# A change to a kernel

A Trainium2 kernel in raw Bass. Each change is traced through the code before it is run; then its result is given, and at the end why.

## The inputs

From the reference program:

~~~python
kernel_name = 'mk_adj_preln_d1_adj_r2_2ffb13'
_drawn_inputs = setup_inputs
def setup_inputs(seed: int=0):
    np.random.seed(seed)
    _w = jnp.asarray
    def _rec_inputs():
        import jax
        import jax.numpy as jnp
        _gk = jax.random.key(seed)
        x = -0.0001538 + 1 * jax.random.normal(jax.random.fold_in(_gk, 1), (64, 128, 384), jnp.float32)
        _a = jax.random.bernoulli(jax.random.fold_in(_gk, 2), 0.125, (64, 128, 128))
        _af = _a.astype(jnp.float32)
        _af = _af * jax.random.uniform(jax.random.fold_in(_gk, 3), (64, 128, 128), jnp.float32, 0.05, 0.999992)
        adj = _af
        return (x, adj)
    x, adj = _rec_inputs()
    def _L0_gnn_setup():
        import jax, jax.numpy as jnp
        import numpy as np
        B, N, D, H = (8, 512, 384, 12)
        HD = D // H
        def _split_heads(x):
            b, n, _ = x.shape
            return x.reshape(b, n, H, HD).transpose(0, 2, 1, 3)
        key = jax.random.key(seed)
        ks = jax.random.split(key, 10)
        input_graph = jax.random.normal(ks[0], (B, N, D), dtype=jnp.float32)
        u = jax.random.uniform(ks[1], (B, N, N), dtype=jnp.float32)
        keep = jax.random.uniform(ks[2], (B, N, N)) < 0.15
        adj = jnp.where(keep, u, 0.0)
        s = 1.0 / np.sqrt(D)
        Wq = jax.random.normal(ks[3], (D, D), dtype=jnp.float32) * s
        bq = jnp.zeros((D,), dtype=jnp.float32)
        Wk = jax.random.normal(ks[4], (D, D), dtype=jnp.float32) * s
        bk = jnp.zeros((D,), dtype=jnp.float32)
        Wv = jax.random.normal(ks[5], (D, D), dtype=jnp.float32) * s
        bv = jnp.zeros((D,), dtype=jnp.float32)
        beta = jnp.asarray(0.1, dtype=jnp.float32)
        return {'input_graph': input_graph, 'adj': adj, 'Wq': Wq, 'bq': bq, 'Wk': Wk, 'bk': bk, 'Wv': Wv, 'bv': bv, 'beta': beta}
    _L0_gnn_all = _L0_gnn_setup()
    _L0_gnn_in = {k: v for k, v in _L0_gnn_all.items() if k in ('Wq', 'bq', 'Wk', 'bk', 'Wv', 'bv', 'beta')}
    del _L0_gnn_all
    return {'x': x, 'adj': adj, 'L0_gnn_Wq': _L0_gnn_in['Wq'], 'L0_gnn_bq': _L0_gnn_in['bq'], 'L0_gnn_Wk': _L0_gnn_in['Wk'], 'L0_gnn_bk': _L0_gnn_in['bk'], 'L0_gnn_Wv': _L0_gnn_in['Wv'], 'L0_gnn_bv': _L0_gnn_in['bv'], 'L0_gnn_beta': _L0_gnn_in['beta']}
def setup_inputs(seed=0):
    import zlib
    import numpy as np
    out = dict(_drawn_inputs(seed))
    spreads = {'L0_gnn_bq': (0.0, 0.8), 'L0_gnn_bk': (0.0, 0.8), 'L0_gnn_bv': (0.0, 0.1)}
    factors = {}
    for name, (base, spread) in spreads.items():
        noise = np.random.default_rng([zlib.crc32(name.encode()), seed]).standard_normal(out[name].shape)
        drawn = base * np.exp(spread * noise) if base else spread * noise
        out[name] = jnp.asarray(drawn.astype(out[name].dtype))
    for name, factor in factors.items():
        out[name] = (out[name] * factor).astype(out[name].dtype)
    return out
~~~

## The kernel

This version passes the check below. Parts that the changes do not touch are left out, as marked.

~~~python
from contextlib import ExitStack
import concourse.bass as bass
from concourse import mybir
F32 = mybir.dt.float32
F32R = mybir.dt.float32r
ALU = mybir.AluOpType
ACT = mybir.ActivationFunctionType
HEADS = 12
GROUP = 4
EPS = 1e-5
MASKED = -9.0e15
LARGEST = 3.4028234663852886e38
TURN = -1.0
MASK_ORDER = [1, 0, 2, 3]
RING = 8
LOADS = [[0], [1], [2, 3], []]
QK_UNITS = 6
STRETCH_1 = [[(0, 0, 7)], [(1, 4, 9), (2, 0, 2)], [(3, 0, 7)], [(4, 5, 9), (5, 0, 3)]]
STRETCH_2 = [[(0, 7, 9), (1, 0, 4)], [(2, 2, 9)], [(3, 7, 9), (4, 0, 5)], [(5, 3, 9)]]
STORE_1 = [[], [1], [], [4]]
STORE_2 = [[0], [], [3], []]
STORE_0 = [[], [], [2], []]
STORE_V = [[], [], [], [5]]
WARM = [8, 2, 2, 3, 7]
SPLIT_ORDER = [0, 1, 2, 3, 4, 6, 5, 7, 8]
def gnn_attention(nc, x, adj, wq, bq, wk, bk, wv, bv, beta, out):
    B, N, D = x.shape
    HD = D // HEADS
    P = 128
    KC = D // P
    HC = P // HD
    NG = B // GROUP
    SCALE = float(HD) ** -0.5
    assert N == P and D % P == 0 and P % HD == 0 and KC == 3 and HC == 4 and NG == 16
    FIRST_LOOP, LAST_LOOP = 2, NG - 5
    FIRST_F = B - GROUP - 2
    x_v = x.rearrange("(g s) t d -> t g s d", s=GROUP)
    adj_v = adj.rearrange("(g s) q k -> q g s k", s=GROUP)
    with ExitStack() as ctx:
        def sb(name, shape, dt=F32):
            return ctx.enter_context(nc.sbuf_tensor(name, shape, dt))
        def pb(name, shape):
            return ctx.enter_context(nc.psum_tensor(name, shape, F32))
        def sem(name):
            return ctx.enter_context(nc.semaphore(name))
# ... lines 46 to 63 left out
        RUN = 2 * KC * HD
        xhat_blocks = sb("xhat_blocks", [P, 2 * HC * RUN])
        xhat_rows = nc.dram_tensor("xhat_rows", [2, P, HC * RUN], F32, kind="Internal").ap()
# ... lines 67 to 75 left out
        FOUR = HC * HD
        probs_blocks = sb("probs_blocks", [P, HC * FOUR])
        probs_rows = nc.dram_tensor("probs_rows", [2, P, HC * FOUR], F32, kind="Internal").ap()
        probs_moved = sb("probs_moved", [P, 2, HC * FOUR])
        v = sb("v", [P, 2, D])
        negmax = sb("negmax", [P, 2, HEADS])
        rowsum = sb("rowsum", [P, 2, HEADS])
        rinv = sb("rinv", [P, GROUP, HEADS])
        probsT = sb("probsT", [P, KC, HC * N])
        outT = sb("outT", [P, D])
        SIX = 2 * KC * HD
        out_blocks = sb("out_blocks", [P, HC * SIX])
        out_rows = nc.dram_tensor("out_rows", [2, P, HC * SIX], F32, kind="Internal").ap()
        later = w_raw.rearrange("p k n -> p (k n)")
        out_moved = later[:, 0:2 * HC * SIX].rearrange("p (i n) -> p i n", i=2)
        y = later[:, 2 * HC * SIX:2 * HC * SIX + GROUP * D].rearrange("p (i n) -> p i n", i=GROUP)
        S_ps = pb("S_ps", [P, HC, 512])
# ... lines 93 to 95 left out
        outT_ps = PT_ps[:, 1, 0:D]
        out_ps = PT_ps[:, 1, 0:D]
        w_loaded, const_loaded = [sem(f"w_loaded{c}") for c in range(3)], sem("const_loaded")
        ident_zeroed, ident_ready = sem("ident_zeroed"), sem("ident_ready")
# ... lines 100 to 105 left out
        adj_loaded = [sem(f"adj_loaded{i}") for i in range(2)]
        bn6_ready, stats_ready, eps_added, rstd_ready = sem("bn6_ready"), sem("stats_ready"), sem("eps_added"), sem("rstd_ready")
        xhat_ready, hT_in_psum = sem("xhat_ready"), sem("hT_in_psum")
        rows_written = [sem(f"rows_written{i}") for i in range(2)]
        blocks_moved, hT_ready = [sem(f"blocks_moved{i}") for i in range(2)], sem("hT_ready")
        h_hi_stored, h_lo_stored = sem("h_hi_stored"), sem("h_lo_stored")
        qk_in_psum = sem("qk_in_psum")
        qk_stored_act, qk_stored_dve = sem("qk_stored_act"), sem("qk_stored_dve")
        mask_ready, bias_ready = sem("mask_ready"), sem("bias_ready")
        v_in_psum, v_stored = sem("v_in_psum"), sem("v_stored")
        scores_in_psum, mask_begun = sem("scores_in_psum"), sem("mask_begun")
        masked_one, masked_two, masked = sem("masked_one"), sem("masked_two"), sem("masked")
        probs_ready = [sem(f"probs_ready{m}") for m in range(KC)]
        probs_rows_written, probs_blocks_moved = sem("probs_rows_written"), [sem(f"probs_blocks_moved{i}") for i in range(2)]
        pT_in_psum = [sem(f"pT_in_psum{m}") for m in range(KC)]
        pT_stored = [sem(f"pT_stored{m}") for m in range(KC)]
        pv_done, outT_stored, out_in_psum = sem("pv_done"), sem("outT_stored"), sem("out_in_psum")
        out_rows_written, out_blocks_moved = sem("out_rows_written"), [sem(f"out_blocks_moved{i}") for i in range(2)]
        rinv_ready, normalised, y_ready = sem("rinv_ready"), sem("normalised"), sem("y_ready")
        third_pv, third_outT, third_out = sem("third_pv"), [sem(f"third_outT{m}") for m in range(KC)], sem("third_out")
        third_normalised, third_ready = sem("third_normalised"), sem("third_ready")
        out_written = [sem(f"out_written{i}") for i in range(GROUP)]
        class Slot:
            def __init__(self, i, off, s):
                self.i, self.off, self.s = i, off, s
                self.static = isinstance(i, int)
                n = 2 * i + off if self.static else FIRST_LOOP
                self.X = n < FIRST_LOOP
                self.M = FIRST_LOOP <= n <= NG - 2
                self.T = self.X or self.M
                self.P = 0 <= n <= NG - 1
                self.A = 1 <= n <= NG
                self.E = 0 <= 4 * (n - 1) + s - 1 < B
                self.O = 0 <= 4 * (n - 1) + s - 2 < B
                self.F = self.static and n >= NG
                self.L = self.O and not self.E
                self.R = self.E and not self.F
                self.Q = self.A and self.P and not (n == NG - 1 and s == GROUP - 1)
                self.W = self.O and not self.F
                first_f = n == NG and s == 0
                self.moved = [2] * (not self.F and 4 * (n - 1) + s - 4 >= 0) + [2, 1] * first_f
                self.turned = [0] * (self.F and self.O and not self.L)
                self.between = self.A or s == GROUP - 1
                self.scores_first = self.A and self.P and s > 0
                self.par = off % 2
# ... lines 151 to 154 left out
                if self.static and not self.T:
                    self.t = B
                self.norms, self.stats = [self.count(2)], [self.count(2) + 1]
                if self.static:
                    if n == -1:
                        self.norms, self.stats = [], [GROUP] if s == GROUP - 1 else []
                    elif n == 0:
                        self.norms, self.stats = [self.t], [self.t + 1] + [12] * (s == GROUP - 1)
                    elif n == 1:
                        self.norms, self.stats = [8 + s, 12 + s], [9 + s, 13 + s] if s < GROUP - 1 else [16]
                    self.norms, self.stats = [q for q in self.norms if q < B], [q for q in self.stats if q < B]
            def count(self, d):
                return 8 * self.i + (4 * (self.off + d) + self.s)
            def groups(self, d):
                return 2 * self.i + (self.off + d)
            def pairs(self, d):
                return self.i + ((self.off + d) // 2 + 1)
            def units(self, u):
                return 12 * self.i + (QK_UNITS * self.off + u)
            def stored_act(self, u):
                return 10 * self.i + (5 * self.off + max(u + 1, 0))
            def stored_dve(self):
                return 2 * self.i + self.off
            def moved_before(self):
                return 4 * self.i + (2 * (self.off - 1) + (self.s - 1) // 2)
            def ring(self, d, s):
                half, low = (self.off + d) // 2, (self.off + d) % 2
                return ((self.i + half) % (RING // 2)) * (2 * GROUP * D) + (low * GROUP + s) * D
            def written(self, d):
                return 2 * self.i + (self.off - 1 + (self.s - 2 - d) // GROUP)
            def pairs_written(self):
                return 4 * self.i + (2 * (self.off - 1) + (self.s - 2) // 2)
            def place(self, q):
                if self.static:
                    return q % (2 * GROUP), q % (RING * GROUP) * D
                if q is self.norms[0]:
                    return self.par * GROUP + self.s, self.ring(2, self.s)
                s = self.s + 1
                return (self.par * GROUP + s) % (2 * GROUP), self.ring(2, s) if s < GROUP else self.ring(3, 0)
        def order(q):
            if isinstance(q, int) and 2 <= q // GROUP <= 3:
                return 2 * GROUP + 2 * (q % GROUP) + q // GROUP - 2
            return q
        def outT_last(m):
            return S_ps[:, m, 0:N]
        def pT_bank(z, m):
            if z.F:
                return (PT_ps[:, 0, :], G_ps[:, 0, :], G_ps[:, 1, :])[m]
            return PT_ps[:, m - 1, :]
        def transposed(z, m):
            return z.e + 1 - (B - GROUP - 1 if m == 0 else 0)
        def loads(g):
            return 64 * (g // 2) if g % 2 == 0 else 64 * (g // 2) + 16
        def started(count):
            return not isinstance(count, int) or count > 0
        def blocks_of(tile, s):
            pair = tile[:, s // 2 * HC * RUN:(s // 2 + 1) * HC * RUN]
            return pair.rearrange("p (c s k e) -> p s c k e", c=HC, s=2, k=KC)[:, s % 2, :, :, :]
        def hT_bank(z):
            return S_ps[:, 0 if z.A else z.s, 0:D]
        def hT_of(z):
            return hT[:, z.s % 2, :] if z.M else hT_bank(z)
        def all_slots(body):
            for n in range(-1, NG + 1):
                for s in range(GROUP):
                    body(Slot(n // 2, n % 2, s))
            for s in range(2):
                body(Slot((NG + 1) // 2, (NG + 1) % 2, s))
        def slots(eng, body):
            for n in range(-1, FIRST_LOOP):
                for s in range(GROUP):
                    body(Slot(n // 2, n % 2, s))
            with eng.Fori(FIRST_LOOP // 2, (LAST_LOOP + 1) // 2) as i:
                for off in range(2):
                    for s in range(GROUP):
                        body(Slot(i, off, s))
            for n in range(LAST_LOOP + 1, NG + 1):
                for s in range(GROUP):
                    body(Slot(n // 2, n % 2, s))
            for s in range(2):
                body(Slot((NG + 1) // 2, (NG + 1) % 2, s))
        block = ctx.enter_context(nc.Block())
        @block.sync
        def _(sp):
            def load_first(q):
                sp.dma_start(x_ring[:, q * D:(q + 1) * D], x[q, :, :]).then_inc(x_first[q], 16)
            def load_weights(c, w, first, last, landed):
                sp.dma_start(w_raw[:, :, c * D + first:c * D + last], w.rearrange("(k p) n -> p k n", p=P)[:, :, first:last]).then_inc(landed, 16)
# ... lines 243 to 247 left out
            with nc.allow_non_contiguous_dma(reason="bias columns, once"):
                sp.dma_start(bq_raw[:, :], bq.rearrange("(m p) -> p m", p=P)).then_inc(const_loaded, 16)
                sp.dma_start(bk_col[:, :], bk.rearrange("(m p) -> p m", p=P)).then_inc(const_loaded, 16)
            sp.dma_start(bv_rows[:, :], bv.rearrange("(a n) -> a n", a=1).broadcast_to([P, D])).then_inc(const_loaded, 16)
            sp.dma_start(beta_col[:, :], beta.rearrange("(a n) -> a n", a=1).broadcast_to([P, 1])).then_inc(const_loaded, 16)
            load_weights(1, wk, 0, D, w_loaded[1])
            sp.dma_start(x_ring[:, (GROUP + 1) * D:2 * GROUP * D].rearrange("p (s d) -> p s d", s=GROUP - 1), x_v[:, 1, 1:, :]).then_inc(x_loaded[1], 16)
            load_weights(2, wv, 0, D, w_loaded[2])
            def write_rows(pair):
                sp.dma_start(xhat_rows[pair, :, :], xhat_blocks[:, pair * HC * RUN:(pair + 1) * HC * RUN]).then_inc(rows_written[pair], 16)
            def read_blocks(pair):
                at = pair * HC * RUN
                for c in range(HC):
                    came = xhat_rows[pair, :, c * RUN:(c + 1) * RUN].rearrange("(r p) n -> p r n", r=HC)
                    goes = xhat_moved[c * HD:(c + 1) * HD, at:at + HC * RUN].rearrange("p (r n) -> p r n", r=HC)
                    sp.dma_start(goes, came).then_inc(blocks_moved[pair], 16)
            def load_ahead(z):
                if z.T and z.s == 1:
                    if started(z.groups(0)):
                        sp.wait_ge(bias_ready, z.count(0) - 1)
                    sp.dma_start(adj_in[(z.par + 1) % 2][:, :, :],
                                 adj_v[:, bass.ds(z.groups(1), 1), :, :].rearrange("q g s k -> q (g s) k")).then_inc(adj_loaded[(z.par + 1) % 2], 16)
                if not (z.static and z.groups(3) >= NG):
                    if z.s == 0:
                        sp.wait_ge(stats_ready, z.count(1) + 2)
                    for q in LOADS[z.s]:
                        sp.dma_start(x_ring[:, bass.ds(z.ring(3, q), D)],
                                     x_v[:, bass.ds(z.groups(3), 1), q, :].rearrange("t g d -> t (g d)")).then_inc(x_loaded[(z.par + 1) % 2], 16)
            def slot(z):
                if z.R:
                    sp.wait_ge(probs_rows_written, 16 * (z.e + 1))
                    for c in range(HC):
                        came = probs_rows[(z.s - 1) % 2, :, c * FOUR:(c + 1) * FOUR].rearrange("(r p) n -> p r n", r=HC)
                        goes = probs_moved[c * HD:(c + 1) * HD, (z.s - 1) % 2, :].rearrange("p (r n) -> p r n", r=HC)
                        sp.dma_start(goes, came).then_inc(probs_blocks_moved[(z.s - 1) % 2], 16)
                load_ahead(z)
                if not (z.static and not 1 <= z.groups(0) <= NG - 3):
                    if z.s % 2 == 1:
                        sp.wait_ge(xhat_ready, order(z.count(2)) + 1)
                        write_rows(z.s // 2)
                    if z.s == 2:
                        sp.wait_ge(rows_written[0], 16 * z.groups(0))
                        read_blocks(0)
                if z.M and z.s == 0:
                    sp.wait_ge(rows_written[1], 16 * z.groups(-1))
                    read_blocks(1)
                if z.W and z.s % 2 == 1:
                    sp.wait_ge(outT_stored, z.o + 1)
                    sp.dma_start(out_rows[1 - z.s // 2, :, :], out_blocks[:, :]).then_inc(out_rows_written, 16)
                if z.Q:
                    sp.wait_ge(probs_ready[0], z.a + 1)
                    sp.dma_start(probs_rows[z.s % 2, :, :], probs_blocks[:, :]).then_inc(probs_rows_written, 16)
                for d in z.moved + z.turned:
                    sp.wait_ge(y_ready, z.o + 1 - d)
                    place = (z.s - 2 - d) % GROUP
                    sp.dma_start(out[bass.ds(z.o - d, 1), :, :].rearrange("b t d -> t (b d)"), y[:, place, :]).then_inc(out_written[place], 16)
                if z.W and z.s % 2 == 1:
                    sp.wait_ge(out_rows_written, 16 * (z.pairs_written() + 1))
                    for b in range(HC):
                        came = out_rows[1 - z.s // 2, :, b * SIX:(b + 1) * SIX].rearrange("(j p) n -> p j n", j=HC)
                        goes = out_moved[b * HD:(b + 1) * HD, 1 - z.s // 2, :].rearrange("p (j n) -> p j n", j=HC)
                        sp.dma_start(goes, came).then_inc(out_blocks_moved[1 - z.s // 2], 16)
                if z.L:
                    for m in range(KC):
                        sp.wait_ge(third_ready, m + 1)
                        sp.dma_start(out[z.o, :, m * P:(m + 1) * P], y[:, GROUP - 1, m * P:(m + 1) * P]).then_inc(out_written[GROUP - 1], 16)
            slots(sp, slot)
            for place in range(GROUP):
                sp.wait_ge(out_written[place], 16 * (NG if place < GROUP - 1 else NG + KC - 1))
        @block.gpsimd
        def _(pool):
            nc.gpsimd.memset(minus_half[:, :], -0.5).then_inc(consts_set, 1)
            nc.gpsimd.memset(eps_col[:, :], EPS).then_inc(consts_set, 1)
            nc.gpsimd.memset(ident[:, :], 0.0).then_inc(ident_zeroed, 1)
            pool.wait_ge(ident_zeroed, 1)
            nc.gpsimd.affine_select(out=ident[:, :], in_=ident[:, :], compare_op=ALU.not_equal, fill=1.0, base=0,
                                    pattern=[[-1, P]], channel_multiplier=1).then_inc(ident_ready, 1)
            pool.wait_ge(consts_set, 2)
            def deviation(q, s):
                pool.wait_ge(stats_ready, order(q) + 1)
                nc.gpsimd.tensor_tensor(var_eps[:, s:s + 1], meanvar[:, s, 1:2], eps_col[:, :], ALU.add).then_inc(eps_added, 1)
                pool.wait_ge(eps_added, order(q) + 1)
                if not isinstance(q, int):
                    pool.wait_ge(xhat_ready, q - 3)
                elif q >= 2 * GROUP:
                    pool.wait_ge(xhat_ready, order(q - 2 * GROUP) + 1)
                nc.gpsimd.tensor_tensor(rstd[:, s:s + 1], var_eps[:, s:s + 1], minus_half[:, :], ALU.pow).then_inc(rstd_ready, 1)
            def weights_low(part):
                pool.wait_ge(w_hi_ready, SPLIT_ORDER.index(part) + 1)
                ws = slice(part * P, (part + 1) * P)
                nc.gpsimd.tensor_tensor(w_lo[:, :, ws], w_raw[:, :, ws], w_hi[:, :, ws].bitcast(F32), ALU.subtract).then_inc(w_lo_pool, 1)
            def slot(z):
                if z.static and z.T and not z.P and z.s == 0:
                    for s in range(GROUP):
                        deviation(s, s)
                    pool.wait_ge(w_lo_dve, 1)
                    weights_low(1)
                    weights_low(2)
                if z.static and z.P and z.groups(0) == 0 and z.s < GROUP - 1:
                    pool.wait_ge(xhat_ready, z.t + 1)
                    weights_low(KC + z.s)
                for d in z.moved + z.turned:
                    back = z.s - 2 - d
                    at = z.ring(-1, back) if back >= 0 else z.ring(-2, GROUP + back)
                    pool.wait_ge(normalised, z.o + 1 - d)
                    place = back % GROUP
                    nc.gpsimd.tensor_tensor(y[:, place, :], y[:, place, :], x_ring[:, bass.ds(at, D)], ALU.add).then_inc(y_ready, 1)
                for q in z.stats:
                    deviation(q, z.place(q)[0])
            slots(pool, slot)
        @block.scalar
        def _(act):
            split = iter(SPLIT_ORDER)
            def weights_high():
                part = next(split)
                act.wait_ge(w_loaded[part // KC] if part else w_first, 16)
                ws = slice(part * P, (part + 1) * P)
                nc.scalar.copy(w_hi[:, :, ws], w_raw[:, :, ws]).then_inc(w_hi_ready, 1)
            weights_high()
            def exponentials(z, m):
                e = (z.s - 1) % 2
                if m == 0:
                    act.wait_ge(masked, z.e + 1)
                    if started(z.e - 1):
                        act.wait_ge(rinv_ready, z.e - 1)
                for j in range(HC):
                    p = probs[:, e, j, m, :]
                    last = nc.scalar.activation(p, p, ACT.Exp, bias=negmax[:, e, j * KC + m:j * KC + m + 1], scale=TURN,
                                                accum_out=rowsum[:, e, m * HC + j:m * HC + j + 1])
                last.then_inc(probs_ready[m], 1)
            def exponentials_ahead(z):
                act.wait_ge(masked, z.a + 1)
                if started(z.a - 1):
                    act.wait_ge(rinv_ready, z.a - 1)
                if started(z.a):
                    act.wait_ge(probs_rows_written, 16 * z.a)
                a = z.s % 2
                blocks = probs_blocks.rearrange("p (c j e) -> p j c e", c=HC, j=HC)
                for j in range(HC):
                    last = nc.scalar.activation(blocks[:, j, :, :], probs[:, a, j, 0, :].rearrange("p (c e) -> p c e", c=HC), ACT.Exp,
                                                bias=negmax[:, a, j * KC:j * KC + 1], scale=TURN, accum_out=rowsum[:, a, j:j + 1])
                last.then_inc(probs_ready[0], 1)
            def store_probsT(z, m):
                act.wait_ge(pT_in_psum[m], transposed(z, m))
                if (z.F or m == 1) and started(z.e):
                    act.wait_ge(pv_done, z.e)
                nc.scalar.copy(probsT[:, m, :], pT_bank(z, m)).then_inc(pT_stored[m], 1)
            def store_qk(z, u):
                act.wait_ge(qk_in_psum, z.units(u + 1))
                if started(z.count(-1) - z.s):
                    act.wait_ge(scores_in_psum, z.count(-1) - z.s)
                stored = qk_stored_dve if u == QK_UNITS - 1 else qk_stored_act
                if u < KC:
                    nc.scalar.activation(qk[z.par][:, u, :], G_ps[:, u % 2, :], ACT.Identity, bias=bq_scaled[:, u:u + 1],
                                         scale=TURN * SCALE).then_inc(stored, 1)
                else:
                    nc.scalar.activation(qk[z.par][:, u, :], G_ps[:, u % 2, :], ACT.Identity,
                                         bias=bk_col[:, u - KC:u - KC + 1]).then_inc(stored, 1)
            def high_part(z):
                if z.M:
                    act.wait_ge(hT_ready, z.t - 11)
                else:
                    act.wait_ge(hT_in_psum, z.t + 1)
                if z.A:
                    act.wait_ge(v_in_psum, z.a + 1)
                nc.scalar.activation(h_hi[(z.par + 1) % 2][:, :, z.s * N:(z.s + 1) * N],
                                     hT_of(z).rearrange("p (k t) -> p k t", k=KC), ACT.Relu).then_inc(h_hi_stored, 1)
            def slot(z):
                if z.L:
                    act.wait_ge(third_pv, KC)
                    nc.scalar.copy(outT[:, (KC - 1) * N:], outT_last(KC - 1)).then_inc(third_outT[KC - 1], 1)
                if z.T and not z.P:
                    high_part(z)
                if z.E:
                    if z.F:
                        exponentials(z, 0)
                    exponentials(z, 1)
                    if z.F and z.A:
                        store_probsT(z, 0)
                if z.P:
                    for u in STORE_0[z.s]:
                        store_qk(z, u)
                if z.E:
                    exponentials(z, 2)
                    if z.F and not z.A:
                        store_probsT(z, 2)
                if z.P:
                    for u in STORE_1[z.s]:
                        store_qk(z, u)
                if z.Q:
                    exponentials_ahead(z)
                if z.E and not z.F:
                    store_probsT(z, 1)
                if z.X and z.P and z.between:
                    high_part(z)
                if z.E and not z.F:
                    store_probsT(z, 2)
                if z.M:
                    high_part(z)
                if z.P:
                    for u in STORE_2[z.s] + STORE_V[z.s] * (z.static and z.groups(0) == 0):
                        store_qk(z, u)
                if z.X and z.P and not z.between:
                    high_part(z)
                if z.static and z.T and not z.P and z.s == 1:
                    weights_high()
                if z.static and z.T and not z.P and z.s == GROUP - 1:
                    weights_high()
                    act.wait_ge(const_loaded, 64)
                    nc.scalar.mul(bq_scaled[:, :], bq_raw[:, :], TURN * SCALE).then_inc(bq_ready, 1)
                    act.wait_ge(bq_ready, 1)
                    weights_high()
                if z.static and z.P and z.groups(0) == 0 and z.s < GROUP - 1:
                    weights_high()
                    if z.s < 2:
                        weights_high()
            slots(act, slot)
        @block.vector
        def _(dve):
            def weights_low(part):
                dve.wait_ge(w_hi_ready, SPLIT_ORDER.index(part) + 1)
                ws = slice(part * P, (part + 1) * P)
                nc.vector.tensor_tensor(w_lo[:, :, ws], w_raw[:, :, ws], w_hi[:, :, ws].bitcast(F32), ALU.subtract).then_inc(w_lo_dve, 1)
            def moments(q, at, s):
                nc.vector.bn_stats(bn6[:, s, :], x_ring[:, bass.ds(at, D)]).then_inc(bn6_ready, 1)
            def statistics(q, s):
                dve.wait_ge(bn6_ready, 1).then_inc(bn6_ready, -1)
                nc.vector.bn_aggr(meanvar[:, s, :], bn6[:, s, :]).then_inc(stats_ready, 1)
            def normalise(z, q):
                s, at = z.place(q)
                dve.wait_ge(rstd_ready, order(q) + 1)
                if z.X and q >= GROUP:
                    dve.wait_ge(hT_in_psum, q - 3)
                if isinstance(q, int) and q < 3 * GROUP:
                    goes, came = xhat[:, s % GROUP, :], x_ring[:, bass.ds(at, D)]
                else:
                    goes, came = blocks_of(xhat_blocks, s % GROUP), x_ring[:, bass.ds(at, D)].rearrange("p (k c e) -> p c k e", k=KC, c=HC)
                nc.vector.tensor_scalar(goes, came, meanvar[:, s, 0:1],
                                        rstd[:, s:s + 1], ALU.subtract, ALU.mult).then_inc(xhat_ready, 1)
            def transpose_blocks(z):
                if z.s % 2 == 0:
                    dve.wait_ge(blocks_moved[z.s // 2], 16 * HC * z.groups(-1))
                nc.vector.transpose(hT[:, z.s % 2, :].rearrange("p (k r e) -> p r k e", k=KC, r=HC), blocks_of(xhat_moved, z.s)).then_inc(hT_ready, 1)
            def low_part(z):
                hs = slice(z.s * N, (z.s + 1) * N)
                dve.wait_ge(h_hi_stored, z.t + 1)
                nc.vector.scalar_tensor_tensor(out=h_lo[(z.par + 1) % 2][:, :, hs], in0=hT_of(z).rearrange("p (k t) -> p k t", k=KC),
                                               scalar=0.0, in1=h_hi[(z.par + 1) % 2][:, :, hs].bitcast(F32),
                                               op0=ALU.max, op1=ALU.subtract).then_inc(h_lo_stored, 1)
            def mask_terms(z):
                if z.s == 0:
                    dve.wait_ge(adj_loaded[z.par], 16 * z.pairs(0))
                if started(z.count(0)):
                    dve.wait_ge(bias_ready, z.count(0))
                nc.vector.tensor_scalar(mask_term[:, :], adj_in[z.par][:, z.s, :], 0.0, TURN * MASKED, ALU.is_le, ALU.mult).then_inc(mask_ready, 1)
            def mask_bias(z):
                if z.static and z.groups(0) == 0 and z.s == 0:
                    dve.wait_ge(const_loaded, 64)
                    nc.vector.tensor_scalar(beta_turned[:, :], beta_col[:, :], TURN, None, ALU.mult).then_inc(beta_ready, 1)
                    dve.wait_ge(beta_ready, 1)
                dve.wait_ge(mask_ready, z.count(0) + 1)
                nc.vector.scalar_tensor_tensor(out=bias[z.par][:, z.s, :], in0=adj_in[z.par][:, z.s, :], scalar=beta_turned[:, 0:1],
                                               in1=mask_term[:, :], op0=ALU.mult, op1=ALU.add).then_inc(bias_ready, 1)
            def store_qk(z, u):
                dve.wait_ge(qk_in_psum, z.units(u + 1))
                if started(z.count(-1) - z.s):
                    dve.wait_ge(scores_in_psum, z.count(-1) - z.s)
                if u < KC:
                    if z.static and z.groups(0) == 1:
                        dve.wait_ge(bq_ready, 1)
                    nc.vector.tensor_scalar(qk[z.par][:, u, :], G_ps[:, u % 2, :], TURN * SCALE, bq_scaled[:, u:u + 1],
                                            ALU.mult, ALU.add).then_inc(qk_stored_dve, 1)
                else:
                    nc.vector.tensor_scalar(qk[z.par][:, u, :], G_ps[:, u % 2, :], bk_col[:, u - KC:u - KC + 1], None,
                                            ALU.add).then_inc(qk_stored_dve, 1)
            def store_outT(z):
                dve.wait_ge(pv_done, z.o + 1)
                if z.W:
                    if z.s % 2 == 0 and started(z.pairs_written()):
                        dve.wait_ge(out_rows_written, 16 * z.pairs_written())
                    nc.vector.transpose(out_blocks.rearrange("p (b s m d) -> p s m b d", b=HC, s=2, m=KC)[:, z.s % 2, :, :, :],
                                        outT_ps.rearrange("p (m b e) -> p m b e", m=KC, b=HC)).then_inc(outT_stored, 1)
                    return
                if z.o > FIRST_F:
                    dve.wait_ge(out_in_psum, z.o - FIRST_F)
                nc.vector.tensor_copy(outT[:, :], outT_ps).then_inc(outT_stored, 1)
            def reciprocals(z):
                dve.wait_ge(probs_ready[2], z.o + 1)
                if started(z.o - 3):
                    dve.wait_ge(normalised, z.o - 3)
                nc.vector.reciprocal(rinv[:, (z.s - 2) % GROUP, :], rowsum[:, z.s % 2, :]).then_inc(rinv_ready, 1)
            def mask(z):
                a = z.s % 2
                dve.wait_ge(bias_ready, z.a + 1)
                if started(z.a - 1):
                    dve.wait_ge(pT_in_psum[2], z.a - 1)
                dve.wait_ge(scores_in_psum, z.a + 1).then_inc(mask_begun, 1)
                for j, signal in zip(MASK_ORDER, (masked_one, masked_two, None, masked)):
                    for m in range(KC):
                        last = nc.vector.tensor_tensor_reduce(probs[:, a, j, m, :], S_ps[:, j, m * N:(m + 1) * N], bias[(z.par + 1) % 2][:, z.s, :],
                                                              1.0, LARGEST, ALU.add, ALU.min, negmax[:, a, j * KC + m:j * KC + m + 1])
                    if signal is not None:
                        last.then_inc(signal, 1)
            def quotient(z, d):
                dve.wait_ge(rinv_ready, z.o + 1 - d)
                back = z.s - 2 - d
                place = back % GROUP
                if d in z.moved:
                    half = back // 2 % 2
                    dve.wait_ge(out_blocks_moved[half], 16 * HC * (z.written(d) + 1))
                    came = out_moved[:, half, :].rearrange("p (j s n) -> p s j n", j=HC, s=2)[:, z.s % 2 ^ d % 2, :, :].rearrange("p j (m d) -> p j m d", m=KC)
                else:
                    dve.wait_ge(out_in_psum, z.o - FIRST_F + 1)
                    came = out_ps.rearrange("p (j m d) -> p j m d", j=HC, m=KC)
                if started(z.written(d)):
                    dve.wait_ge(out_written[place], 16 * z.written(d))
                nc.vector.tensor_tensor(y[:, place, :].rearrange("p (j m d) -> p j m d", j=HC, m=KC), came,
                                        rinv[:, place, :].rearrange("p (j m) -> p j m", m=KC).unsqueeze(3).broadcast_to([P, HC, KC, HD]),
                                        ALU.mult).then_inc(normalised, 1)
            def add_bv(z):
                dve.wait_ge(v_in_psum, z.a + 1)
                if started(z.a - 1):
                    dve.wait_ge(pv_done, z.a - 1)
                nc.vector.tensor_tensor(v[:, z.s % 2, :], v_ps, bv_rows[:, :], ALU.add).then_inc(v_stored, 1)
            def store_probsT(z, m):
                dve.wait_ge(pT_in_psum[m], transposed(z, m))
                dve.wait_ge(pv_done, z.e)
                nc.vector.tensor_copy(probsT[:, m, :], pT_bank(z, m)).then_inc(pT_stored[m], 1)
            def transpose_probs(z):
                dve.wait_ge(probs_blocks_moved[(z.s - 1) % 2], 64 * (z.moved_before() + 1))
                if started(z.e):
                    dve.wait_ge(pv_done, z.e)
                nc.vector.transpose(probsT[:, 0, :].rearrange("p (j r e) -> p r j e", j=HC, r=HC),
                                    probs_moved[:, (z.s - 1) % 2, :].rearrange("p (r j e) -> p r j e", r=HC, j=HC)).then_inc(pT_stored[0], 1)
            def last_output(z):
                reciprocals(z)
                dve.wait_ge(out_in_psum, z.o - FIRST_F)
                for m in range(KC - 1):
                    dve.wait_ge(third_pv, m + 1)
                    nc.vector.tensor_copy(outT[:, m * N:(m + 1) * N], outT_last(m)).then_inc(third_outT[m], 1)
                dve.wait_ge(out_written[GROUP - 1], 16 * z.written(0))
                dve.wait_ge(rinv_ready, z.o + 1)
                x_last = x_ring[:, z.place(z.o)[1]:z.place(z.o)[1] + D]
                for m in range(KC):
                    cols, hs = slice(m * P, (m + 1) * P), slice(m * HC, (m + 1) * HC)
                    dve.wait_ge(third_out, m + 1)
                    nc.vector.tensor_tensor(y[:, GROUP - 1, cols].rearrange("p (h d) -> p h d", d=HD), outT_last(m).rearrange("p (h d) -> p h d", d=HD),
                                            rinv[:, GROUP - 1, hs].unsqueeze(2).broadcast_to([P, HC, HD]), ALU.mult).then_inc(third_normalised, 1)
                    dve.wait_ge(third_normalised, m + 1)
                    nc.vector.tensor_tensor(y[:, GROUP - 1, cols], y[:, GROUP - 1, cols], x_last[:, cols], ALU.add).then_inc(third_ready, 1)
            def slot(z):
                if z.static and z.T and not z.P:
# ... lines 600 to 610 left out
                    last_output(z)
                    return
                if z.F and z.A:
                    mask(z)
                if z.O and not z.F:
                    reciprocals(z)
                if z.scores_first:
                    mask(z)
                if z.O:
                    store_outT(z)
                if z.A and not z.F and not z.scores_first:
                    mask(z)
                if z.M:
                    transpose_blocks(z)
                for q in z.norms[:1]:
                    normalise(z, q)
                if z.F and z.O:
                    reciprocals(z)
                for d in z.moved:
                    quotient(z, d)
                if z.A:
                    add_bv(z)
                if z.R:
                    transpose_probs(z)
                if z.F and z.A:
                    quotient(z, 0)
                    store_probsT(z, 1)
                    store_probsT(z, 2)
                elif z.F:
                    store_probsT(z, 0)
                    store_probsT(z, 1)
                    quotient(z, 0)
                if z.T and not z.P and z.s > 0 or z.X and z.A and not z.E:
                    low_part(z)
                first = z.static and z.groups(0) == 0
                if first and 0 < z.s < GROUP - 1:
                    weights_low(2 * KC + z.s - 1)
                for n, q in enumerate(z.stats):
                    s, at = z.place(q)
                    if z.static and q <= GROUP + 1:
                        dve.wait_ge(x_first[q] if q == GROUP else x_loaded[1], 16)
                    elif z.static and q % GROUP == 0:
                        dve.wait_ge(x_loaded[q // GROUP % 2], loads(q // GROUP))
                    elif not z.static and s % GROUP == 0:
                        dve.wait_ge(x_loaded[(z.par + 1) % 2], 64 * z.i + loads(3 + z.off))
                    moments(q, at, s)
                    if n == 0 and z.P and not first:
                        mask_terms(z)
                    statistics(q, s)
                    if n == 0 and first:
                        low_part(z)
                if z.P:
                    if first or not z.stats:
                        mask_terms(z)
                    mask_bias(z)
                if z.T and z.P and not first and (z.E or not z.A):
                    low_part(z)
                for q in z.norms[1:]:
# ... lines 669 to 676 left out
        def _(pe):
            pe.wait_ge(ident_ready, 1)
            def terms(par, k, cols, rows):
                hi, lo = h_hi[par], h_lo[par]
                return ((w_hi[:, k, cols], hi[:, k, rows]), (w_lo[:, k, cols], hi[:, k, rows]), (w_hi[:, k, cols], lo[:, k, rows]))
# ... lines 682 to 699 left out
            def scores(z):
                if started(z.a):
                    pe.wait_ge(masked, z.a)
                    pe.wait_ge(v_stored, z.a)
                if z.X or z.M and z.s == 0:
                    pe.wait_ge(h_lo_stored, z.t)
                if z.s == 0:
                    pe.wait_ge(qk_stored_act, z.stored_act(-2))
                ts = slice(z.s * N, (z.s + 1) * N)
                qk_a = qk[(z.par + 1) % 2]
                for m in range(KC):
                    if z.s == 0 and m == KC - 1:
                        pe.wait_ge(qk_stored_dve, z.stored_dve())
                    for j in range(HC):
                        rs = slice(j * HD, (j + 1) * HD)
                        last = nc.tensor.matmul(S_ps[:, j, m * N:(m + 1) * N], qk_a[rs, m, ts], qk_a[rs, KC + m, ts],
                                                start=True, stop=True, tile_position=(j * HD, 0))
                last.then_inc(scores_in_psum, 1)
            def probs_times_v(z):
                pe.wait_ge(v_stored, z.o + 1)
                if z.F and z.o > FIRST_F:
                    pe.wait_ge(normalised, z.o)
                pe.wait_ge(pT_stored[0], z.o + 1)
                pe.wait_ge(pT_stored[2], z.o + 1)
                for m in range(KC):
                    for j in range(HC):
                        h = j * KC + m if z.W else m * HC + j
                        last = nc.tensor.matmul(outT_ps[j * HD:(j + 1) * HD, m * N:(m + 1) * N], v[:, z.s % 2, h * HD:(h + 1) * HD],
                                                probsT[:, h // HC, h % HC * N:(h % HC + 1) * N], start=True, stop=True, tile_position=(0, j * HD))
                last.then_inc(pv_done, 1)
            def transpose_probs(z, m):
                pe.wait_ge(probs_ready[m], z.e + 1)
                if z.F:
                    last_in_ring = z.e == B - GROUP - 1
                    pe.wait_ge(pT_stored[1 if last_in_ring and m == 0 else m], z.e)
                elif m == 1 and started(z.e):
                    pe.wait_ge(pT_stored[1], z.e)
                elif m == 2 and started(z.e):
                    pe.wait_ge(outT_stored, z.e)
                for j in range(HC):
                    last = nc.tensor.transpose(pT_bank(z, m)[:, j * N:(j + 1) * N], probs[:, (z.s - 1) % 2, j, m, :], ident[:, :])
                last.then_inc(pT_in_psum[m], 1)
            def transpose_out(z):
                pe.wait_ge(outT_stored, z.o + 1)
                for m in range(KC):
                    last = nc.tensor.transpose(out_ps[:, m * N:(m + 1) * N], outT[:, m * N:(m + 1) * N], ident[:, :])
                last.then_inc(out_in_psum, 1)
            def values(z):
                pe.wait_ge(masked_one, z.a + 1)
                if z.static and z.a == 0:
                    pe.wait_ge(w_lo_dve, 1 + KC)
                pairs = [(hh, ww) for k in range(KC)
                         for ww, hh in terms((z.par + 1) % 2, k, slice(2 * D, 3 * D), slice(z.s * N, (z.s + 1) * N))]
                for n, (hh, ww) in enumerate(pairs):
                    last = nc.tensor.matmul(v_ps, hh, ww, start=(n == 0), stop=(n == len(pairs) - 1))
                last.then_inc(v_in_psum, 1)
            def transpose_xhat(z):
                pe.wait_ge(xhat_ready, order(z.t) + 1)
                if z.A:
                    pe.wait_ge(masked_two, z.a + 1)
                elif started(z.t - 3):
                    pe.wait_ge(h_lo_stored, z.t - 3)
                for k in range(KC):
                    last = nc.tensor.transpose(hT_bank(z)[:, k * N:(k + 1) * N], xhat[:, z.s, k * P:(k + 1) * P], ident[:, :])
                last.then_inc(hT_in_psum, 1)
            def warm(count):
                for _ in range(count):
                    nc.tensor.matmul(G_ps[:, 1, 0:P], ident[:, :], ident[:, :], start=True, stop=True)
            def last_output(z):
                pe.wait_ge(v_stored, z.o + 1)
                pe.wait_ge(normalised, z.o)
                for m in range(KC):
                    pe.wait_ge(pT_stored[m], z.o + 1)
                    for j in range(HC):
                        h = m * HC + j
                        last = nc.tensor.matmul(outT_last(m)[j * HD:(j + 1) * HD, :], v[:, z.s % 2, h * HD:(h + 1) * HD],
                                                probsT[:, m, j * N:(j + 1) * N], start=True, stop=True, tile_position=(0, j * HD))
                    last.then_inc(third_pv, 1)
                for m in range(KC):
                    pe.wait_ge(third_outT[m], 1)
                    nc.tensor.transpose(outT_last(m), outT[:, m * N:(m + 1) * N], ident[:, :]).then_inc(third_out, 1)
            def slot(z):
                if z.L:
                    last_output(z)
                    return
                if z.F:
                    if z.A:
                        scores(z)
                    probs_times_v(z)
                    transpose_probs(z, 0)
                    if z.A:
                        values(z)
                    transpose_probs(z, 1)
                    transpose_out(z)
                    transpose_probs(z, 2)
                    return
                if z.X and not z.P:
                    warm(WARM[z.s])
                    transpose_xhat(z)
                    if z.s == GROUP - 1:
                        warm(WARM[GROUP])
                if z.A and z.scores_first:
                    scores(z)
                if z.O:
                    probs_times_v(z)
                if z.A and not z.scores_first:
                    scores(z)
                if z.P:
                    for part in STRETCH_1[z.s]:
                        project(z, *part)
                if z.A:
                    values(z)
                if z.E:
                    transpose_probs(z, 1)
                if z.X and z.P and z.between:
                    transpose_xhat(z)
                if z.E:
                    transpose_probs(z, 2)
                if z.P:
                    for part in STRETCH_2[z.s]:
                        project(z, *part)
                if z.X and z.P and not z.between:
                    transpose_xhat(z)
            slots(pe, slot)
_INS = ['x', 'adj', 'L0_gnn_Wq', 'L0_gnn_bq', 'L0_gnn_Wk', 'L0_gnn_bk', 'L0_gnn_Wv', 'L0_gnn_bv', 'L0_gnn_beta']
def kernel(**inputs):
# ... lines 826 to 831 left out
    for name in _INS:
# ... lines 833 to 836 left out
        args.append(nc.dram_tensor(f"in_{name}_dram", a.shape, _mybir.dt.from_np(a.dtype), kind="ExternalInput").ap())
    out = nc.dram_tensor("out_0_dram", inputs["x"].shape, _mybir.dt.from_np(_np.dtype("float32")), kind="ExternalOutput").ap()
# ... lines 839 to 842 left out
~~~

## The check

Each version is built for the chip and then run in the instruction-level simulator with its race detector on. The run must end, and the outputs must be finite and agree with the reference within bounds. A version can fail by a data race, a semaphore race, a deadlock, NaN or inf, wrong values, a read of memory that it has not written, or a refusal by the build. The simulator fills memory that was never written with NaN and refuses most reads of bytes that still belong to an earlier tile.

## Change 1, to the kernel above

~~~diff
--- before.py
+++ after.py
@@ -121,7 +121,8 @@
         pT_stored = [sem(f"pT_stored{m}") for m in range(KC)]
         pv_done, outT_stored, out_in_psum = sem("pv_done"), sem("outT_stored"), sem("out_in_psum")
         out_rows_written, out_blocks_moved = sem("out_rows_written"), [sem(f"out_blocks_moved{i}") for i in range(2)]
-        rinv_ready, normalised, y_ready = sem("rinv_ready"), sem("normalised"), sem("y_ready")
+        rinv_ready, y_ready = sem("rinv_ready"), sem("y_ready")
+        moved_normalised, normalised = sem("moved_normalised"), sem("normalised")
         third_pv, third_outT, third_out = sem("third_pv"), [sem(f"third_outT{m}") for m in range(KC)], sem("third_out")
         third_normalised, third_ready = sem("third_normalised"), sem("third_ready")
         out_written = [sem(f"out_written{i}") for i in range(GROUP)]
@@ -336,6 +337,17 @@
                 pool.wait_ge(w_hi_ready, SPLIT_ORDER.index(part) + 1)
                 ws = slice(part * P, (part + 1) * P)
                 nc.gpsimd.tensor_tensor(w_lo[:, :, ws], w_raw[:, :, ws], w_hi[:, :, ws].bitcast(F32), ALU.subtract).then_inc(w_lo_pool, 1)
+            def quotient(z, d):
+                pool.wait_ge(rinv_ready, z.o + 1 - d)
+                back = z.s - 2 - d
+                place, half = back % GROUP, back // 2 % 2
+                pool.wait_ge(out_blocks_moved[half], 16 * HC * (z.written(d) + 1))
+                came = out_moved[:, half, :].rearrange("p (j s n) -> p s j n", j=HC, s=2)[:, z.s % 2 ^ d % 2, :, :].rearrange("p j (m d) -> p j m d", m=KC)
+                if started(z.written(d)):
+                    pool.wait_ge(out_written[place], 16 * z.written(d))
+                nc.gpsimd.tensor_tensor(y[:, place, :].rearrange("p (j m d) -> p j m d", j=HC, m=KC), came,
+                                        rinv[:, place, :].rearrange("p (j m) -> p j m", m=KC).unsqueeze(3).broadcast_to([P, HC, KC, HD]),
+                                        ALU.mult).then_inc(moved_normalised, 1)
             def slot(z):
                 if z.static and z.T and not z.P and z.s == 0:
                     for s in range(GROUP):
@@ -349,7 +361,11 @@
                 for d in z.moved + z.turned:
                     back = z.s - 2 - d
                     at = z.ring(-1, back) if back >= 0 else z.ring(-2, GROUP + back)
-                    pool.wait_ge(normalised, z.o + 1 - d)
+                    if d in z.moved:
+                        quotient(z, d)
+                        pool.wait_ge(moved_normalised, z.o + 1 - d)
+                    else:
+                        pool.wait_ge(normalised, z.o + 1 - FIRST_F)
                     place = back % GROUP
                     nc.gpsimd.tensor_tensor(y[:, place, :], y[:, place, :], x_ring[:, bass.ds(at, D)], ALU.add).then_inc(y_ready, 1)
                 for q in z.stats:
@@ -533,8 +549,11 @@
                 nc.vector.tensor_copy(outT[:, :], outT_ps).then_inc(outT_stored, 1)
             def reciprocals(z):
                 dve.wait_ge(probs_ready[2], z.o + 1)
-                if started(z.o - 3):
-                    dve.wait_ge(normalised, z.o - 3)
+                if not z.F or z.o < FIRST_F + GROUP:
+                    if started(z.o - 3):
+                        dve.wait_ge(moved_normalised, z.o - 3)
+                else:
+                    dve.wait_ge(normalised, z.o - 3 - FIRST_F)
                 nc.vector.reciprocal(rinv[:, (z.s - 2) % GROUP, :], rowsum[:, z.s % 2, :]).then_inc(rinv_ready, 1)
             def mask(z):
                 a = z.s % 2
@@ -548,22 +567,14 @@
                                                               1.0, LARGEST, ALU.add, ALU.min, negmax[:, a, j * KC + m:j * KC + m + 1])
                     if signal is not None:
                         last.then_inc(signal, 1)
-            def quotient(z, d):
-                dve.wait_ge(rinv_ready, z.o + 1 - d)
-                back = z.s - 2 - d
-                place = back % GROUP
-                if d in z.moved:
-                    half = back // 2 % 2
-                    dve.wait_ge(out_blocks_moved[half], 16 * HC * (z.written(d) + 1))
-                    came = out_moved[:, half, :].rearrange("p (j s n) -> p s j n", j=HC, s=2)[:, z.s % 2 ^ d % 2, :, :].rearrange("p j (m d) -> p j m d", m=KC)
-                else:
-                    dve.wait_ge(out_in_psum, z.o - FIRST_F + 1)
-                    came = out_ps.rearrange("p (j m d) -> p j m d", j=HC, m=KC)
-                if started(z.written(d)):
-                    dve.wait_ge(out_written[place], 16 * z.written(d))
-                nc.vector.tensor_tensor(y[:, place, :].rearrange("p (j m d) -> p j m d", j=HC, m=KC), came,
-                                        rinv[:, place, :].rearrange("p (j m) -> p j m", m=KC).unsqueeze(3).broadcast_to([P, HC, KC, HD]),
-                                        ALU.mult).then_inc(normalised, 1)
+            def quotient(z):
+                dve.wait_ge(rinv_ready, z.o + 1)
+                dve.wait_ge(out_in_psum, z.o - FIRST_F + 1)
+                place = (z.s - 2) % GROUP
+                if started(z.written(0)):
+                    dve.wait_ge(out_written[place], 16 * z.written(0))
+                nc.vector.tensor_tensor(y[:, place, :].rearrange("p (h d) -> p h d", d=HD), out_ps.rearrange("p (h d) -> p h d", d=HD),
+                                        rinv[:, place, :].unsqueeze(2).broadcast_to([P, HEADS, HD]), ALU.mult).then_inc(normalised, 1)
             def add_bv(z):
                 dve.wait_ge(v_in_psum, z.a + 1)
                 if started(z.a - 1):
@@ -626,20 +637,18 @@
                     normalise(z, q)
                 if z.F and z.O:
                     reciprocals(z)
-                for d in z.moved:
-                    quotient(z, d)
                 if z.A:
                     add_bv(z)
                 if z.R:
                     transpose_probs(z)
                 if z.F and z.A:
-                    quotient(z, 0)
+                    quotient(z)
                     store_probsT(z, 1)
                     store_probsT(z, 2)
                 elif z.F:
                     store_probsT(z, 0)
                     store_probsT(z, 1)
-                    quotient(z, 0)
+                    quotient(z)
                 if z.T and not z.P and z.s > 0 or z.X and z.A and not z.E:
                     low_part(z)
                 first = z.static and z.groups(0) == 0
@@ -718,7 +727,7 @@
             def probs_times_v(z):
                 pe.wait_ge(v_stored, z.o + 1)
                 if z.F and z.o > FIRST_F:
-                    pe.wait_ge(normalised, z.o)
+                    pe.wait_ge(normalised, z.o - FIRST_F)
                 pe.wait_ge(pT_stored[0], z.o + 1)
                 pe.wait_ge(pT_stored[2], z.o + 1)
                 for m in range(KC):
@@ -767,7 +776,7 @@
                     nc.tensor.matmul(G_ps[:, 1, 0:P], ident[:, :], ident[:, :], start=True, stop=True)
             def last_output(z):
                 pe.wait_ge(v_stored, z.o + 1)
-                pe.wait_ge(normalised, z.o)
+                pe.wait_ge(normalised, z.o - FIRST_F)
                 for m in range(KC):
                     pe.wait_ge(pT_stored[m], z.o + 1)
                     for j in range(HC):
~~~

### Trace

1. The hunks, in the diff's order.
 - Semaphores: `moved_normalised` is added and `normalised` stays.
 - Pool gets `quotient(z, d)`. It reads `out_moved` and `rinv`, writes `y[:, place, :]`, waits `rinv_ready`, `out_blocks_moved[half]` and `out_written[place]`, and increments `moved_normalised`.
 - Pool's slot loop calls it for `d in z.moved`, and otherwise waits `normalised >= z.o + 1 - FIRST_F`.
 - DVE `reciprocals` chooses between the two semaphores.
 - DVE `quotient` keeps only the PSUM case, with a flat head view.
 - DVE's slot drops the `z.moved` loop.
 - PE's `probs_times_v` and `last_output` wait `normalised >= z.o - FIRST_F`.

2. Which samples fall to which engine? FIRST_F = 64-4-2 = 58, and o = 4(n-1)+s-2, as `self.O` implies.
 - The non-F `[2]` starts at n=2, s=0 (4+0-4 = 0), where o=2 and the sample is 0. It runs to n=15, s=3, where o=57 and the sample is 55.
 - `[2, 1] * first_f` at n=16, s=0 (o=58) adds samples 56 and 57.
 - `turned` holds 0 for o=58..62, and o=63 is the L slot.
 - So `moved_normalised` ends at 58 and `normalised` at 5. Every sample is taken once, in order, each semaphore being incremented by one engine.

3. Pool's own waits. For sample q = o-d, Pool waits `moved_normalised >= o+1-d = q+1`, which its q-th quotient has just supplied. For o=58 it waits `normalised >= 1`, and for o=62, 5. The product and the following add both touch `y[:, place, :]` on Pool, and the skill page on GpSimd warns that consecutive Pool instructions are no barrier between cores. The semaphore wait between them supplies that order; both are also partition-local.

4. Does `reciprocals` still protect `rinv`? Place (s-2)%4 was last used by sample o-4.
 - Non-F: `moved_normalised >= o-3` means quotient o-4 has completed.
 - F with o=58..61: `z.o < 62`, so the waits are 55..58, for samples 54..57, all Pool's.
 - o=62: `normalised >= 62-3-58 = 1`, which is sample 58. o=63: 2, which is sample 59.
 
 The switch falls at exactly the right sample. Before the F slots `not z.F` short-circuits, and no register value is compared in Python. At o=2 the expression is -1, and `started` leaves the wait out.

5. Does the new Pool-to-DVE dependence close a cycle?
 - DVE in slot o waits for quotient o-4, which Pool runs in its slot o-2. That quotient needs `rinv_ready` of o-4 and the moved pair containing o-4, both fed by DVE's earlier slots.
 - `normalise` in slot o needs `rstd_ready` from Pool's preceding slot, behind quotient o-3 there. For s=1, o=4k+3: sample 4k is in pair (4k, 4k+1), which SP writes at slot o-2 after `outT_stored >= 4k+2`, supplied by DVE's slot o-2. For s=0, o=4k+2: sample 4k-1 is in a pair written at s=1, three slots back.
 - Before reading that pair back, SP waits `y_ready >= o'-1`, for sample o'-2. Pool does that one in slot o' without needing the pair of o'.
 
 All edges run backwards in time.

6. The transition at n=16, s=0. Pool takes 56 and 57 before waiting for 58. They need `rinv_ready` 57 and 58, from DVE at n=15, s=2 and s=3. DVE's `reciprocals` there needs 55 moved quotients, the last made in Pool's slot n=15, s=2. `half = back//2 % 2` gives -4//2%2 = 0 and -3//2%2 = 0. Pair (56, 57) was written at s=3 with half 1-3//2 = 0. `written` is 16-1-1 = 14, so the wait is 64*15, and half 0 has had 15 pairs: (0,1), (4,5), up to (56,57). The sub-index `z.s % 2 ^ d % 2` gives 0 and 1. DVE's sample 58 waits `out_written[2] >= 16*14`, matching samples 2, 6, ..., 54.

7. Can SP overwrite `out_moved[half]`, or `out_rows`, under Pool's read? SP's read-back for pair (o-1, o) follows `y_ready >= o-1`, so samples up to o-2 are multiplied and added. The previous user of the half is (o-5, o-4). The earlier write of `out_rows` follows the previous slot's `y_ready >= o-2`, covering sample o-3; Pool had to see `out_blocks_moved` for o-5 and o-4 first. The same chain stops another pair from incrementing `out_blocks_moved[half]` while Pool waits on a count there. Each wait is for the full 64 per pair, as the DMA page requires.

8. `y` lies over `w_raw`, and Pool now makes its first write at sample 0, n=2. Are the weight readers finished? Pool's own `weights_low` calls raise `w_lo_pool`, and PE waits for all five before `values(0)`, upstream of the moved blocks that Pool awaits. The visible DVE `weights_low` calls fall in group 0, before `reciprocals(0)`, whose `rinv_ready` Pool awaits; DVE is strict FIFO. PE also waits `w_lo_dve >= 1 + KC` before `values(0)`, upstream of `v_stored`, `pv_done` and the moved blocks. ACT's copies precede the `w_hi_ready` waits of those subtractions. Some DVE slot lines are left out, but that PE wait covers the full DVE count.

9. Reuse of `y` places: Pool waits `out_written[place] >= 16*written(d)`. At n=2 this is 0, at n=3 it is 16, so the earlier store has landed. The next store to that place waits for `y_ready` of the new sample.

10. PE over `out_ps`, which shares `PT_ps[:, 1]` with `outT_ps`: o=59 waits `normalised >= 1`, sample 58 read; o=62 waits 4, sample 61; `last_output` at o=63 writes `S_ps` instead and waits 5, sample 62. These equal the former counts minus 58. DVE still makes those five quotients and can reach them: for o=59 the wait is met by slot 58's last DVE work, which waits on `transpose_out` of 58, earlier on PE.

11. Operand legality and values. Pool's operands are `out_moved`, `rinv` and `y`, all in SBUF, so the ban on PSUM for GpSimd is kept; `out_ps` stays with DVE. The shapes are [128, 4, 3, 32] with a zero-step broadcast in the last dim, the form DVE used. The flat `(h d)` view of `out_ps`, `y` and `rinv` gives the same elements as `(j m d)`, since j*3+m runs 0..11 in order. Values are therefore unchanged.

12. Removed waits: DVE no longer waits on `out_blocks_moved`, or on `out_written` for moved samples. `store_outT` keeps its own `out_rows_written` wait, and x_ring loads stay behind SP's `y_ready` waits. One added semaphore is small against the 256 on the core, of which some are reserved.

13. Weighing: no fault was found. The riskiest new access is Pool's read of `rinv` against DVE's later `reciprocal`, closed by `dve.wait_ge(moved_normalised, z.o - 3)` and, from o=62, `normalised >= z.o - 3 - FIRST_F`. The forecast is a pass; what remains is left-out lines and Pool's register use for the new loop counts.

Verdict before the run: it passes the check (chance of passing: 91 in 100).

### Result

The version passed the check. It also gave the right result on a Trainium2 chip.

## Why change 1 passed

A near version failed with a semaphore race:

~~~text
SemaphoreRace: DVE (I-4603) increments semaphore 166:normalised from 58 to 59 and is not ordered after Pool (I-1187)'s wait for it >= 56, which can be met by Pool (I-1185) (incremented it to 56) and also by this update: on hardware the wait may pass after either.
~~~

From that version to this one:

~~~diff
--- before.py
+++ after.py
@@ -122,5 +122,6 @@
         pv_done, outT_stored, out_in_psum = sem("pv_done"), sem("outT_stored"), sem("out_in_psum")
         out_rows_written, out_blocks_moved = sem("out_rows_written"), [sem(f"out_blocks_moved{i}") for i in range(2)]
-        rinv_ready, normalised, y_ready = sem("rinv_ready"), sem("normalised"), sem("y_ready")
+        rinv_ready, y_ready = sem("rinv_ready"), sem("y_ready")
+        moved_normalised, normalised = sem("moved_normalised"), sem("normalised")
         third_pv, third_outT, third_out = sem("third_pv"), [sem(f"third_outT{m}") for m in range(KC)], sem("third_out")
         third_normalised, third_ready = sem("third_normalised"), sem("third_ready")
@@ -347,5 +348,5 @@
                 nc.gpsimd.tensor_tensor(y[:, place, :].rearrange("p (j m d) -> p j m d", j=HC, m=KC), came,
                                         rinv[:, place, :].rearrange("p (j m) -> p j m", m=KC).unsqueeze(3).broadcast_to([P, HC, KC, HD]),
-                                        ALU.mult).then_inc(normalised, 1)
+                                        ALU.mult).then_inc(moved_normalised, 1)
             def slot(z):
                 if z.static and z.T and not z.P and z.s == 0:
@@ -358,14 +359,16 @@
                     pool.wait_ge(xhat_ready, z.t + 1)
                     weights_low(KC + z.s)
+                for d in z.moved + z.turned:
+                    back = z.s - 2 - d
+                    at = z.ring(-1, back) if back >= 0 else z.ring(-2, GROUP + back)
+                    if d in z.moved:
+                        quotient(z, d)
+                        pool.wait_ge(moved_normalised, z.o + 1 - d)
+                    else:
+                        pool.wait_ge(normalised, z.o + 1 - FIRST_F)
+                    place = back % GROUP
+                    nc.gpsimd.tensor_tensor(y[:, place, :], y[:, place, :], x_ring[:, bass.ds(at, D)], ALU.add).then_inc(y_ready, 1)
                 for q in z.stats:
                     deviation(q, z.place(q)[0])
-                for d in z.moved + z.turned:
-                    if d in z.moved:
-                        quotient(z, d)
-                    back = z.s - 2 - d
-                    at = z.ring(-1, back) if back >= 0 else z.ring(-2, GROUP + back)
-                    pool.wait_ge(normalised, z.o + 1 - d)
-                    place = back % GROUP
-                    nc.gpsimd.tensor_tensor(y[:, place, :], y[:, place, :], x_ring[:, bass.ds(at, D)], ALU.add).then_inc(y_ready, 1)
             slots(pool, slot)
         @block.scalar
@@ -547,6 +550,9 @@
             def reciprocals(z):
                 dve.wait_ge(probs_ready[2], z.o + 1)
-                if started(z.o - 3):
-                    dve.wait_ge(normalised, z.o - 3)
+                if not z.F or z.o < FIRST_F + GROUP:
+                    if started(z.o - 3):
+                        dve.wait_ge(moved_normalised, z.o - 3)
+                else:
+                    dve.wait_ge(normalised, z.o - 3 - FIRST_F)
                 nc.vector.reciprocal(rinv[:, (z.s - 2) % GROUP, :], rowsum[:, z.s % 2, :]).then_inc(rinv_ready, 1)
             def mask(z):
@@ -722,5 +728,5 @@
                 pe.wait_ge(v_stored, z.o + 1)
                 if z.F and z.o > FIRST_F:
-                    pe.wait_ge(normalised, z.o)
+                    pe.wait_ge(normalised, z.o - FIRST_F)
                 pe.wait_ge(pT_stored[0], z.o + 1)
                 pe.wait_ge(pT_stored[2], z.o + 1)
@@ -771,5 +777,5 @@
             def last_output(z):
                 pe.wait_ge(v_stored, z.o + 1)
-                pe.wait_ge(normalised, z.o)
+                pe.wait_ge(normalised, z.o - FIRST_F)
                 for m in range(KC):
                     pe.wait_ge(pT_stored[m], z.o + 1)
~~~

The easiest place to break was the counter of finished quotients, since two engines now produce them: Pool for samples 0 to 57, DVE for 58 to 62. The near version gave both `.then_inc(normalised, 1)`. Its message names Pool's wait for 56, which follows sample 55 at `z.o` = 57. DVE's increment from 58 to 59, for sample 58, could meet that wait as well.

The printed waits do not order DVE behind it, nor behind Pool's increment to 56 that it counts. At `z.o` = 58 `reciprocals` asks for only 55, and `out_written[place]` for 16*14, which covers sample 54. A count of 56 could therefore be reached with sample 55's product unfinished.

The passing version increments `moved_normalised` in Pool's `quotient` alone and `normalised` in DVE's alone. Pool's wait for `z.o + 1 - d` can be met by Pool only. The later waits are rebased: `z.o + 1 - FIRST_F` on Pool, `z.o - FIRST_F` on PE, and in `reciprocals` the switch at `FIRST_F + GROUP` = 62, where the previous user of the `rinv` place becomes sample 58, DVE's first. The rule is that a wait must not be reachable by an increment that is ordered neither after the wait nor after the increments it counts; the message shows such a case.

The trace in hindsight. The forecast was right. Step 2 decided it: "each semaphore being incremented by one engine", with totals 58 and 5; steps 4 and 10 confirm the rebased counts. Step 13 ranked the `rinv` reuse as riskiest, while the near version broke on the shared counter.

Step 6 is false in "needs 55 moved quotients, the last made in Pool's slot n=15, s=2". At `z.o` = 56 and 57 `z.o - 3` gives 53 and 54; the 54th is sample 53, made at `z.o` = 55, n=15, s=1. The count 55 belongs to `z.o` = 58. The conclusion there survives, the need being earlier.

Step 10 is false in "slot 58's last DVE work". At n=16 `z.F and z.A` holds, so DVE calls `quotient(z)` before `store_probsT(z, 1)` and `store_probsT(z, 2)`. PE's wait at `z.o` = 59 is met by that `quotient(z)`, so the conclusion stands.

Step 8 partly rests on left-out DVE slot lines; the check and the chip run show no fault there.

To carry over. When part of a counted job moves to a second engine, check whether both engines increment the same semaphore without order between them; if the counter is split, recompute every wait's base and the sample at which it switches.
